# A change to a kernel

A Trainium2 kernel in raw Bass. Each change is traced through the code before it is run; then its result is given, and at the end why.

## The inputs

From the reference program:

~~~python
kernel_name = 'mk_gps_d2_gnn_r16_1bb50b'
~~~

The reference program's inputs, by name, type and shape:

~~~text
x: float32 [3125, 256]
src: int32 [100000]
dst: int32 [100000]
L0_gnn_W: float32 [256, 256]
L0_gnn_att_src: float32 [4, 64]
L0_gnn_att_dst: float32 [4, 64]
L0_gnn_bias: float32 [256]
L0_mix_ln1_g: float32 [256]
L0_mix_ln1_b: float32 [256]
L0_mix_Wx: float32 [256, 256]
L0_mix_bx: float32 [256]
L0_mix_Wq: float32 [32, 4]
L0_mix_Wk: float32 [32, 4]
L0_mix_Wv: float32 [32, 32]
L0_mix_Wo: float32 [256, 256]
L0_mix_bo: float32 [256]
L0_mix_ln2_g: float32 [256]
L0_mix_ln2_b: float32 [256]
L0_mix_W1: float32 [256, 1024]
L0_mix_b1: float32 [1024]
L0_mix_W2: float32 [1024, 256]
L0_mix_b2: float32 [256]
L0_ffn_Wr: float32 [256, 8]
L0_ffn_br: float32 [8]
L0_ffn_ln_g: float32 [8, 256]
L0_ffn_ln_b: float32 [8, 256]
L0_ffn_W1: float32 [8, 256, 1024]
L0_ffn_b1: float32 [8, 1024]
L0_ffn_W2: float32 [8, 1024, 256]
L0_ffn_b2: float32 [8, 256]
L1_gnn_W1: float32 [256, 512]
L1_gnn_a_src1: float32 [4, 128]
L1_gnn_a_dst1: float32 [4, 128]
L1_gnn_b1: float32 [512]
L1_gnn_W2: float32 [512, 512]
L1_gnn_a_src2: float32 [4, 128]
L1_gnn_a_dst2: float32 [4, 128]
L1_gnn_b2: float32 [512]
L1_gnn_W3: float32 [512, 256]
L1_gnn_a_src3: float32 [1, 256]
L1_gnn_a_dst3: float32 [1, 256]
L1_gnn_b3: float32 [256]
L1_gnn_M1: float32 [256, 256]
L1_gnn_mb1: float32 [256]
L1_gnn_M2: float32 [256, 128]
L1_gnn_mb2: float32 [128]
L1_gnn_M3: float32 [128, 256]
L1_gnn_mb3: float32 [256]
L1_mix_w_qkv: float32 [1536, 256]
L1_mix_w_out: float32 [256, 512]
L1_mix_b_out: float32 [256]
L1_ffn_sW1: float32 [256, 256]
L1_ffn_sb1: float32 [256]
L1_ffn_sW2: float32 [256, 128]
L1_ffn_sb2: float32 [128]
L1_ffn_sW3: float32 [128, 256]
L1_ffn_sb3: float32 [256]
L1_ffn_eW1: float32 [4, 256, 128]
L1_ffn_eb1: float32 [4, 128]
L1_ffn_eW2: float32 [4, 128, 64]
L1_ffn_eb2: float32 [4, 64]
L1_ffn_eW3: float32 [4, 64, 256]
L1_ffn_eb3: float32 [4, 256]
L1_ffn_gW: float32 [256, 4]
L1_ffn_gb: float32 [4]
~~~

## The kernel

This version passes the check below. Parts that the changes do not touch are left out, as marked.

~~~python
from contextlib import ExitStack
import concourse.bass as bass
from concourse import mybir
ALU = mybir.AluOpType
ACT = mybir.ActivationFunctionType
AX_X = mybir.AxisListType.X
F32 = mybir.dt.float32
BF16 = mybir.dt.bfloat16
I32 = mybir.dt.int32
ds = bass.ds
N = 3125
R = 125
T = N // R
U = 5
D = 256
P = 128
# ... lines 17 to 23 left out
class Stage:
    def __init__(self, nc, name):
        self.nc, self.name, self.ctx, self.sems = nc, name, ExitStack(), []
# ... lines 27 to 29 left out
    def sb(self, name, shape, dt=F32):
        return self.ctx.enter_context(self.nc.sbuf_tensor(f"{self.name}_{name}", shape, dt))
    def ps(self, name, banks):
        return self.ctx.enter_context(self.nc.psum_tensor(f"{self.name}_{name}", [P, banks, 512], F32))
    def sem(self, name):
        h = self.nc.alloc_semaphore(f"{self.name}_{name}")
        self.sems.append(h)
        return h
# ... lines 38 to 44 left out
def tile_dma(eng, dst, src, sem):
    eng.dma_start(dst[0:CUT], src[0:CUT]).then_inc(sem, 16)
    eng.dma_start(dst[CUT:R], src[CUT:R]).then_inc(sem, 16)
# ... lines 48 to 60 left out
NW = N // W5
CAP = 256
ALIGN = 32
EDGES = 100000
EP = EDGES // R
# ... lines 66 to 74 stand in the diff
        wu = s.sb("wu", [R, EP])
        qb = s.sb("qb", [R, EP, 2])
# ... lines 77 to 83 left out
        loaded, coded, stored = s.sem("loaded"), s.sem("coded"), s.sem("stored")
        hot, counted, summed, prefix = s.sem("hot"), s.sem("counted"), s.sem("summed"), s.sem("prefix")
        spent, joined, copies_out, padded = s.sem("spent"), s.sem("joined"), s.sem("copies_out"), s.sem("padded")
        block = s.block()
        @block.sync
        def _(sp):
            sp.dma_start(srci[:], m.src.rearrange("(p c) -> p c", p=R)).then_inc(loaded, 16)
            sp.dma_start(dsti[:], m.dst.rearrange("(p c) -> p c", p=R)).then_inc(loaded, 16)
            sp.wait_ge(joined, 1)
            for k in range(COPIES):
                at = k * COPY_ROWS * CAP + CAP - ALIGN * k
                sp.dma_start(m.QV[at:at + EDGES].rearrange("(p c) -> p c", p=R), edge[:]).then_inc(copies_out, 16)
            sp.wait_ge(coded, 1)
            sp.dma_start(m.QB[0:EDGES].rearrange("(p c) k -> p c k", p=R), qb[:]).then_inc(stored, 16)
            sp.dma_start(m.QB[EDGES:EDGES + CAP].rearrange("(p c) k -> p c k", p=P), pad[:]).then_inc(stored, 16)
            sp.wait_ge(summed, 3)
# ... lines 100 to 105 stand in the diff
            for k in range(COPIES):
                begin, end = k * COPY_ROWS * CAP, (k + 1) * COPY_ROWS * CAP
                at = begin + CAP - ALIGN * k
                for x in (m.QV[begin:at], m.QV[at + EDGES:end]):
                    act.dma_start(x.rearrange("(p c) -> p c", c=8), padv[0:x.shape[0] // 8, :]).then_inc(copies_out, 16)
        @block.vector
        def _(dve):
# ... lines 113 to 120 left out
            nc.vector.scalar_tensor_tensor(out=edge[:], in0=dstf[:], scalar=float(N), in1=srcf[:], op0=ALU.mult, op1=ALU.add).then_inc(joined, 1)
# ... lines 122 to 138 left out
            nc.vector.tensor_reduce(hist[:], psh[0:25, :, 0:25].rearrange("p n b -> p b n"), AX_X, ALU.add).then_inc(summed, 1)
            dve.wait_ge(prefix, 1)
            nc.vector.tensor_reduce(base[:], psh[0:25, 0, 0:25], AX_X, ALU.add)
            nc.vector.tensor_copy(histT[:], psh[0:25, 1, 0:25]).then_inc(summed, 1)
# ... lines 143 to 148 stand in the diff
            with pe.Fori(0, 4) as i:
                for par in range(2):
# ... lines 151 to 158 left out
            nc.tensor.transpose(psh[0:25, 1, 0:25], hist[:], m.ident[0:25, 0:25]).then_inc(prefix, 1)
            pe.wait_ge(summed, 2)
# ... lines 161 to 169 stand in the diff
        rel, b = s.sb("rel", [R, G, CAP]), s.sb("b", [R, G, CAP])
        ge0, inside = s.sb("ge0", [R, G, CAP]), s.sb("inside", [R, G, CAP])
        cnt = s.sb("cnt", [R, 1])
        off, offw, fives = s.sb("off", [P, R]), s.sb("offw", [P, R]), s.sb("fives", [P, T])
        pst, pss = s.ps("pst", G), s.ps("pss", 1)
        loaded, ready, turned, summed, total, copied = [s.sem(x) for x in ("loaded", "ready", "turned", "summed", "total", "copied")]
        block = s.block()
# ... lines 177 to 183 stand in the diff
            rows = m.QV.rearrange("(r e) -> r e", e=CAP)
            for g in range(G):
                nc.gpsimd.indirect_dma_start(out=win[:, g, :], out_offset=None, in_=rows,
                                             in_offset=bass.IndirectOffsetOnAxis(ap=at[:, g:g + 1], axis=0)).then_inc(loaded, 16)
        @block.vector
        def _(dve):
# ... lines 190 to 196 left out
            nc.vector.scalar_tensor_tensor(out=at[:], in0=row8[:], scalar=1.0 - COPIES * COPY_ROWS, in1=row0[:], op0=ALU.mult, op1=ALU.add).then_inc(at_ready, 1)
# ... lines 198 to 202 left out
            nc.vector.tensor_scalar(offw[:], m.pcol[:, 0:1].to_broadcast([P, R]), 1.0 / QW, None, ALU.mult)
            nc.vector.drain()
            nc.vector.tensor_tensor(offw[:], m.iota[:, 0:R], offw[:], ALU.subtract)
            nc.vector.scalar_tensor_tensor(out=off[:], in0=m.pcol[:, 0:1].to_broadcast([P, R]), scalar=1.0 - T / QW, in1=off[:], op0=ALU.mult, op1=ALU.add)
            nc.vector.drain()
            for op in (ALU.add, ALU.subtract):
# ... lines 209 to 216 stand in the diff
            nc.vector.drain()
# ... lines 218 to 220 left out
            flat = "p g e -> p (g e)"
            nc.vector.tensor_scalar(ge0[:].rearrange(flat), rel[:].rearrange(flat), 0.0, None, ALU.is_ge)
            nc.vector.drain()
            nc.vector.scalar_tensor_tensor(out=inside[:].rearrange(flat), in0=rel[:].rearrange(flat), scalar=float(QW),
                                           in1=ge0[:].rearrange(flat), op0=ALU.is_lt, op1=ALU.mult)
            nc.vector.drain()
            nc.vector.tensor_reduce(cnt[:], inside[:].rearrange(flat), AX_X, ALU.add).then_inc(summed, 1)
            dve.wait_ge(total, 1)
# ... lines 229 to 234 stand in the diff
                    for c in range(2):
                        last = nc.tensor.transpose(pst[:, g, (2 * j + c) * R:(2 * j + c + 1) * R], x[:, g, c * P:(c + 1) * P], m.ident[0:R, 0:R])
                last.then_inc(turned, 1)
            pe.wait_ge(summed, 1)
# ... lines 239 to 257 stand in the diff
            numbers = steps.unsqueeze(1).to_broadcast([P, PAIRS, R, 2])
            def lowered(t):
                dve.wait_ge(both_ready, t + 1)
                nc.vector.tensor_tensor(nl[:, t % 2], nl[:, t % 2], ln[:, t % 2], ALU.subtract).then_inc(nl_ready, 1)
            for t in range(T):
                if t > 1:
                    dve.wait_ge(full, (t - 1) * 7)
                for c in range(2):
                    for oh, c0 in ((ohq, 0), (ohb, 2)):
                        code = K[:, c0 + c, t, :].rearrange("p (x y) -> p x y", y=2).unsqueeze(2).to_broadcast([P, PAIRS, R, 2])
                        last = nc.vector.tensor_tensor(oh[:, t % 2, c], code, numbers, ALU.is_equal)
# ... lines 269 to 274 stand in the diff
            for t in range(T):
                pe.wait_ge(hot, t + 1)
                for j, windows in JOBS:
# ... lines 278 to 280 left out
                    nc.tensor.matmul(ps[0:R, j, 0:nw * R], own[:, t, :], ownw[:, w0:w0 + nw, :].rearrange("p w b -> p (w b)"), start=True, stop=False)
# ... lines 282 to 287 left out
        def _(act):
# ... lines 289 to 291 left out
            for t in range(T):
                if t > 1:
                    act.wait_ge(nl_out[t % 2], (t // 2) * 32)
                for j, windows in JOBS:
# ... lines 296 to 298 left out
                    nc.scalar.activation(ln[:, t % 2, w0:w0 + nw, :], counted, ACT.Ln, bias=neg[:, 1:2])
                    nc.scalar.activation(nl[:, t % 2, w0:w0 + nw, :], counted, ACT.Relu, bias=neg[:, 0:1], scale=-NEG).then_inc(free, 1)
                nc.scalar.drain().then_inc(both_ready, 1)
        @block.sync
        def _(sp):
# ... lines 304 to 312 stand in the diff
        e = s.sb("e", [P, 2, 2])
        relq = s.sb("relq", [P, T, 2])
        ohb, ohq = s.sb("ohb", [P, 2, R], BF16), s.sb("ohq", [P, T, 2, QW], BF16)
        nl, ln = s.sb("nl", [R, T, R]), s.sb("ln", [R, T, R])
        off, offw, ownw, neg = s.sb("off", [R, 1]), s.sb("offw", [R, R]), s.sb("ownw", [R, T, R]), s.sb("neg", [R, 2])
        tcol, own = s.sb("tcol", [R, T]), s.sb("own", [R, T])
        ps = s.ps("ps", 7)
        loaded, hot, full, added, zeroed = [s.sem(x) for x in ("loaded", "hot", "full", "added", "zeroed")]
        starts_in, counted, logged, finished, out = [s.sem(x) for x in ("starts_in", "counted", "logged", "finished", "out")]
        block = s.block()
# ... lines 323 to 326 left out
        def dve_part(dve):
# ... lines 328 to 343 left out
            with dve.Fori(0, T) as t:
# ... lines 345 to 363 left out
                flat = "p w b -> p (w b)"
                nc.vector.scalar_tensor_tensor(out=nl[:].rearrange(flat), in0=ownw[:].rearrange(flat), scalar=own[:, ds(t, 1)],
                                               in1=nl[:].rearrange(flat), op0=ALU.mult, op1=ALU.add).then_inc(counted, 1)
                dve.wait_ge(logged, t + 1)
                nc.vector.tensor_tensor(nl[:], nl[:], ln[:], ALU.subtract).then_inc(finished, 1)
# ... lines 369 to 374 left out
        def pe_part(pe):
            with pe.Fori(0, T) as t:
                with pe.Fori(0, BLOCKS) as r:
                    pe.wait_ge(hot, t * BLOCKS + r + 1)
                    for j, windows in JOBS:
                        for x, w in enumerate(windows):
                            for c in range(2):
# ... lines 382 to 387 stand in the diff
            with sp.Fori(0, T) as t:
                with sp.Fori(0, BLOCKS) as r:
                    wait_apart(sp, s.tick, added, t * BLOCKS + r + 1)
                    wait_apart(sp, s.tick, zeroed, t + 1)
                    at = sp.snap(r * CAP)
                    sp.dma_start(e[:], m.QB[ds(at, CAP)].rearrange("(p c) k -> p c k", p=P)).then_inc(loaded, 16)
# ... lines 394 to 397 left out
        def _(sp):
            either(sp, sp_part)
        @block.vector
        def _(dve):
            either(dve, dve_part)
        @block.scalar
        def _(act):
            either(act, act_part)
        @block.tensor
        def _(pe):
            either(pe, pe_part)
class Stats:
    def __init__(self, nc, s, mean, rstd, again=None):
        self.nc, self.mean, self.rstd, self.again = nc, mean, rstd, again
        self.st = s.sb("st", [R, T, 6])
        self.half, self.var, self.std, self.eps = s.sb("half", [R, T]), s.sb("var", [R, T]), s.sb("std", [R, T]), s.sb("eps", [R, 1])
        self.var_ready, self.std_ready = s.sem("var_ready"), s.sem("std_ready")
    def take(self, t, row):
        self.nc.vector.bn_stats(self.st[:, t, :], row)
    def finish(self, dve):
        nc, mean, half, var, st = self.nc, self.mean, self.half, self.var, self.st
# ... lines 419 to 438 left out
    def root(self, act):
        for n in range(1 if self.again is None else 2):
            act.wait_ge(self.var_ready, n + 1)
            self.nc.scalar.activation(self.std[:], self.var[:], ACT.Sqrt, bias=self.eps[:, 0:1]).then_inc(self.std_ready, 1)
def stage_stats(nc, name, rows, mean, rstd, rows_in=None, again=None):
# ... lines 444 to 446 left out
        sums = Stats(nc, s, mean, rstd, again)
        block = s.block()
        @block.vector
        def _(dve):
            if rows_in is not None:
                dve.wait_ge(rows_in, 32)
            for t in range(T):
                sums.take(t, rows[:, t, :])
            sums.finish(dve)
        @block.scalar
        def _(act):
            sums.root(act)
def stage_norm(nc, m, name, rows, mean, rstd, outT, out_rows=None, affine=None):
    with Stage(nc, name) as s:
        xn = s.sb("xn", [R, U, D])
        ps = s.ps("ps", U)
        normed, turned, free = s.sem("normed"), s.sem("turned"), s.sem("free")
        kept, loaded = s.sem("kept"), s.sem("loaded")
        if affine is not None:
            gb = s.sb("gb", [P, 4])
        block = s.block()
# ... lines 468 to 518 left out
        wt, bt = s.sb("w", [P, KC, MC * P]), s.sb("b", [P, MC])
        ps = s.ps("ps", 2 * MC)
        loaded, full, free = s.sem("loaded"), s.sem("full"), s.sem("free")
        block = s.block()
        @block.sync
        def _(sp):
            sp.dma_start(wt[:], w.rearrange("(c p) n -> p c n", p=P)).then_inc(loaded, 16)
            sp.dma_start(bt[:], bias).then_inc(loaded, 16)
# ... lines 527 to 549 left out
    def __init__(self, nc, s, sources, outs, readers, setup=None):
# ... lines 551 to 554 left out
        self.ps = s.ps("ps", 3 * len(outs))
# ... lines 556 to 595 left out
def stage_gat_project(nc, m, g, feed, KC, w, att_s, att_d, bias, AL, HX, kept=None, ahead=None, folds=None):
    H, F, HF = g.heads, g.feat, g.heads * g.feat
    PARTS = max(HF // 256, 1)
    HP, WP = H // PARTS, HF // PARTS
    SC = 2 * H // PARTS
# ... lines 601 to 606 left out
            att, prod = s.sb("att", [P, 2, HF]), s.sb("prod", [P, 2, HF])
        bt = s.sb("bt", [R, HF])
        xs = s.sb("xs", [P, U, KC, R])
        ps = s.ps("ps", 3 * PARTS)
        loaded, folded, bias_in = s.sem("loaded"), s.sem("folded"), s.sem("bias_in")
# ... lines 612 to 614 left out
            rows, pst = s.sb("rows", [R, U, KC * P]), s.ps("pst", 2)
            rows_in, turned = [s.sem(f"rows_in{k}") for k in range(U)], s.sem("turned")
        block = s.block()
# ... lines 618 to 729 left out
def stage_gat_attend(nc, m, g, AL, HX, OUT, X=None, spare=None):
    H, F, HG = g.heads, g.feat, min(g.heads, 2)
    PASSES, UT, BODY = H // HG, HG * T, HG * TURN
    LOOPED = 4 if HG == 2 else 3
    W = HG * F
    with Stage(nc, g.name + "a") as s:
        als, nl = s.sb("als", [R, H, N]), s.sb("nl", [R, 2, N])
# ... lines 737 to 745 left out
        spread, als_ready = s.sem("spread"), s.sem("als_ready")
# ... lines 747 to 751 left out
        block = s.block()
# ... lines 753 to 1006 left out
    def __init__(self, name, heads, feat, out):
        self.name, self.heads, self.feat, self.out = name, heads, feat, out
def graph_attention(nc, m, g, AL, HX, OUT, X=None, spare=None):
# ... lines 1010 to 1018 left out
        loaded, turned, left_in, right_in = s.sem("loaded"), s.sem("turned"), s.sem("left_in"), s.sem("right_in")
        first, first_out, second, second_out, third, added = [s.sem(n) for n in ("first", "first_out", "second", "second_out", "third", "added")]
        sums = Stats(nc, s, mean, rstd)
        NGR = len(FOURS)
        block = s.block()
# ... lines 1024 to 1026 left out
        def _(sp):
            sp.dma_start(w1[:], a["L1_gnn_M1"].rearrange("(c p) n -> p c n", p=P)).then_inc(loaded, 16)
            sp.dma_start(b1[:], a["c_mb1"]).then_inc(loaded, 16)
            sp.dma_start(w2[:], a["L1_gnn_M2"].rearrange("(c p) n -> p c n", p=P)).then_inc(loaded, 16)
            sp.dma_start(b2[:], a["c_mb2"]).then_inc(loaded, 16)
            sp.dma_start(w3[:], a["L1_gnn_M3"]).then_inc(loaded, 16)
# ... lines 1033 to 1116 left out
def stage_add_row(nc, name, vectors, X, more=None):
    with Stage(nc, name) as s:
        vt = s.sb("v", [R, len(vectors), D])
        loaded = s.sem("loaded")
        block = s.block()
        @block.sync
        def _(sp):
            for j, v in enumerate(vectors):
                sp.dma_start(vt[:, j, :], v.partition_broadcast(R)).then_inc(loaded, 16)
# ... lines 1126 to 1135 left out
    def __init__(self, nc, s, m, q, K, rows, X):
        self.nc, self.m, self.q, self.K, self.rows, self.X = nc, m, q, K, rows, X
        self.n = sum(x.shape[0] for _, x in rows)
        self.right, self.qT = s.sb("right", [self.n, D]), s.sb("qT", [K + 1, 3, 4 * R])
        self.pst, self.pso = s.ps("pst", 2), s.ps("pso", 4)
        self.loaded, self.ones_set, self.turned = s.sem("right_in"), s.sem("ones_set"), s.sem("q_turned")
        self.moved, self.full, self.free = s.sem("q_moved"), s.sem("sum_full"), s.sem("sum_free")
# ... lines 1143 to 1148 left out
        nc, K = self.nc, self.K
# ... lines 1150 to 1176 left out
    def add(self, dve, tiles=range(T)):
# ... lines 1178 to 1183 left out
        block = s.block()
        @block.sync
        def _(sp):
            sm.load(sp)
        @block.gpsimd
        def _(pool):
            sm.ones(nc.gpsimd)
        @block.tensor
        def _(pe):
            sm.multiply(pe)
        @block.scalar
        def _(act):
            sm.move(act)
        @block.vector
        def _(dve):
            sm.add(dve)
def stage_mix(nc, m, a, MIX, XN, mean, rstd, ahead, ahead_in):
    KR, HEADS, DH = 4, 8, 32
# ... lines 1202 to 1210 left out
            ps = s.ps("ps", 6)
# ... lines 1212 to 1215 left out
            def _(sp):
                sp.dma_start(wo[:], a["L0_mix_Wo"].rearrange("(c p) n -> p c n", p=P)).then_inc(loaded, 16)
                sp.wait_ge(loaded, 16)
# ... lines 1219 to 1246 left out
            def _(act):
                act.wait_ge(step, 2)
                nc.scalar.activation(q, q, ACT.Exp).then_inc(ex, 1)
                act.wait_ge(step, 4)
                nc.scalar.activation(k, k, ACT.Exp).then_inc(ex, 1)
# ... lines 1252 to 1275 left out
            def _(sp):
                sm.load(sp)
                for dst, src in ahead:
                    sp.dma_start(dst, src).then_inc(ahead_in, 16)
            @block.gpsimd
            def _(pool):
                sm.ones(nc.gpsimd)
            @block.tensor
            def _(pe):
                sm.multiply(pe)
            @block.scalar
            def _(act):
                sm.move(act)
                sums.root(act)
            @block.vector
            def _(dve):
                for t in range(T):
                    sm.add(dve, [t])
                    nc.vector.drain()
                    sums.take(t, XN[:, t, :])
                sums.finish(dve)
def stage_norm_logits(nc, m, name, rows, mean, rstd, outT, w, b, E, PR, kept=None):
    RINGS = 4
    with Stage(nc, name) as s:
        wt, bt = s.sb("w", [P, 2, E]), s.sb("b", [R, E])
        xn = s.sb("xn", [R, RINGS, D]) if kept is None else None
        ps, psl = s.ps("ps", RINGS), s.ps("psl", 1)
        loaded, normed, turned, copied, full = [s.sem(n) for n in ("loaded", "normed", "turned", "copied", "full")]
        block = s.block()
# ... lines 1305 to 1307 left out
        def _(sp):
            sp.dma_start(wt[:], w.rearrange("(c p) e -> p c e", p=P)).then_inc(loaded, 16)
            sp.dma_start(bt[:], b.partition_broadcast(R)).then_inc(loaded, 16)
# ... lines 1311 to 1342 left out
        def _(act):
            for t in range(T):
                act.wait_ge(turned, t + 1)
                nc.scalar.activation(outT[:, :, t * R:(t + 1) * R], ps[:, t % RINGS, 0:2 * R].rearrange("p (c n) -> p c n", c=2), ACT.Copy).then_inc(copied, 1)
class GateMath:
    def __init__(self, nc, s, PR, E, second_softmax, GATE, PICK=None):
        self.nc, self.PR, self.E, self.second_softmax, self.GATE, self.PICK = nc, PR, E, second_softmax, GATE, PICK
        self.red, self.cmp, self.rank = s.sb("red", [R, T]), s.sb("cmp", [R, T, E]), s.sb("rank", [R, T, E])
        self.step, self.ex = s.sem("gate_step"), s.sem("gate_ex")
# ... lines 1352 to 1356 left out
    def compute(self, dve):
        nc, PR, E, GATE, PICK = self.nc, self.PR, self.E, self.GATE, self.PICK
        wide = [R, T, E]
        drain = nc.vector.drain
# ... lines 1361 to 1391 left out
        if self.second_softmax:
            nc.vector.tensor_reduce(self.red[:], PR, AX_X, ALU.max)
            drain()
            nc.vector.tensor_tensor(PR, PR, self.spread(self.red[:]), ALU.subtract).then_inc(self.step, 1)
# ... lines 1396 to 1400 left out
def stage_gates(nc, m, name, PR, E, GATE, PICK, ahead, ahead_in):
    with Stage(nc, name) as s:
        gm = GateMath(nc, s, PR, E, False, GATE, PICK)
        block = s.block()
        @block.sync
        def _(sp):
            for dst, src in ahead:
                sp.dma_start(dst, src).then_inc(ahead_in, 16)
        @block.vector
        def _(dve):
            gm.compute(dve)
# ... lines 1412 to 1442 stand in the diff
            nc.gpsimd.memset(MIX[:, :, W:W + 1], 1.0)
        @block.vector
# ... lines 1445 to 1485 stand in the diff
        def _(pe):
            def turn(t):
# ... lines 1488 to 1490 left out
                for c in range(2):
                    last = nc.tensor.transpose(pst[:, t % 2, c * R:(c + 1) * R], XN[:, t, c * P:(c + 1) * P], m.ident[0:R, 0:R])
                last.then_inc(turned, 1)
            def products(t):
                pe.wait_ge(copied, t + 1)
                if t >= RINGS:
                    for out in (mix_out, gat_out, score_out):
                        pe.wait_ge(out, t - RINGS + 1)
                for to, right, n in ((psm, wm, W), (psg, wg, HF + SC)):
# ... lines 1500 to 1532 stand in the diff
                    act.wait_ge(full, t - XS + 1)
                nc.scalar.activation(xs[:, t % XS].rearrange("p c n -> p (c n)"), pst[:, t % 2, 0:2 * R], ACT.Copy).then_inc(copied, 1)
# ... lines 1535 to 1537 left out
def stage_dense_product(nc, m, a, w1, w2, w_in, ROWS_, mean, rstd, X, layers):
    MH, JOBS_, GROUPS_, XR = 8, 16, T // U, U + 1
    with Stage(nc, "mlp") as s:
        s.sems.append(w_in)
        gb, b1, b2 = s.sb("gb", [P, 4]), s.sb("b1", [P, MH]), s.sb("b2", [R, D])
# ... lines 1543 to 1547 left out
        for n, (w, att_s, att_d, fold_to) in enumerate(layers):
            kc, hf = fold_to.shape[1], w.shape[1]
            wt, att, arrived = s.sb(f"fold_w{n}", [P, kc, hf]), s.sb(f"fold_att{n}", [P, 2, hf]), s.sem(f"fold_in{n}")
            folding.append((wt, att, arrived, w, att_s, att_d, fold_to))
        prod = s.sb("prod", [P, 2, 512])
        block = s.block()
        @block.sync
        def _(sp):
            for dst, src in ((gb[:], a["c_ln2"]), (b1[:], a["c_mlp_b1"][:, 0, :]), (b2[:], a["L0_mix_b2"].partition_broadcast(R))):
                sp.dma_start(dst, src).then_inc(small_in, 16)
            for wt, att, arrived, w, att_s, att_d, _ in folding:
                sp.dma_start(wt[:], w.rearrange("(c p) n -> p c n", p=P)).then_inc(arrived, 16)
                for x, v in enumerate((att_s, att_d)):
                    sp.dma_start(att[:, x, :], v.rearrange("h f -> (h f)").partition_broadcast(P)).then_inc(arrived, 16)
        @block.vector
        def _(dve):
            def fold(n, c):
                wt, att, arrived, _, _, _, fold_to = folding[n]
                heads, hf = fold_to.shape[2] // 2, wt.shape[2]
# ... lines 1567 to 1660 left out
NT = 2 * N // ET + 8
# ... lines 1662 to 1664 left out
def stage_route(nc, m, XN, AGAIN, GATE, PICK, TOKEN, PLACE, WGT, EID):
    E = 8
# ... lines 1667 to 1674 left out
        ps, psi = s.ps("ps", 2), s.ps("psi", 1)
        counted, normed, placed, listed, rows_out = [s.sem(x) for x in ("counted", "normed", "placed", "listed", "rows_out")]
        block = s.block()
        flat, byexpert = "p e t -> p (e t)", "p e t -> p t e"
        @block.sync
        def _(sp):
            for k in range(T // U):
                sp.wait_ge(normed, k + 1)
                tile_dma(sp, m.XR[k * U * R:(k + 1) * U * R].rearrange("(t p) d -> p t d", p=R), XN[:, k * U:(k + 1) * U, :], rows_out)
            sp.wait_ge(rows_out, 32 * (T // U))
        @block.scalar
        def _(act):
            for t in range(T):
                last = nc.scalar.activation(XN[:, t, :], XN[:, t, :], ACT.Identity, scale=AGAIN[:, t:t + 1])
                if t % U == U - 1:
                    last.then_inc(normed, 1)
# ... lines 1691 to 1795 left out
        x_in, sm_in = [[s.sem(f"{x}{p}") for p in range(IN)] for x in ("x_in", "sm_in")]
        wa_in = [s.sem(f"wa_in{p}") for p in range(3)]
        turned, xe_ready, h_full, h_ready, y_full, y_ready = [s.sem(n) for n in ("turned", "xe_ready", "h_full", "h_ready", "y_full", "y_ready")]
        block = s.block()
# ... lines 1800 to 1917 left out
        sums = Stats(nc, s, mean, rstd)
        sm = SmallProduct(nc, s, m, GATE.rearrange("p e t -> p t e"), E, [(0, b2)], X)
        block = s.block()
# ... lines 1921 to 1923 left out
        def _(sp):
            sm.load(sp)
            for x in y_out:
                sp.wait_ge(x, 16 * (NT // 2))
            for k, g in enumerate(groups):
                for c in range(2):
                    tile_dma(sp, yb[:, c, g, :], results[:, c, g, :], y_in[k])
        @block.gpsimd
        def _(pool):
            sm.ones(nc.gpsimd)
        @block.tensor
        def _(pe):
            sm.multiply(pe)
        @block.scalar
        def _(act):
            sm.move(act)
            sums.root(act)
# ... lines 1941 to 1962 left out
            both, eps = s.sb("both", [R, 2, HEADS]), s.sb("eps", [R, 1])
            ps, psd = s.ps("ps", 6), s.ps("psd", 1)
            rows, rows_in = s.sb("rows", [R, 2, D]), s.sem("rows_in")
            loaded, centred, full, free, v_free, squared, var_ready, std_ready, k_ready, v_ready, dotted = [
                s.sem(n) for n in ("loaded", "centred", "full", "free", "v_free", "squared", "var_ready", "std_ready", "k_ready", "v_ready", "dotted")]
            block = s.block()
            @block.sync
            def _(sp):
                for c in range(2):
                    sp.dma_start(wkv[:, c], a["w_kvT"][c * P:(c + 1) * P]).then_inc(loaded, 16)
                for j, v in enumerate(vectors):
                    sp.dma_start(rows[:, j, :], v.partition_broadcast(R)).then_inc(rows_in, 16)
# ... lines 1975 to 2045 left out
                def root(t):
                    act.wait_ge(var_ready, t + 1)
                    nc.scalar.activation(std[:, t % 2, :], var[:, t % 2, :], ACT.Sqrt, bias=eps[:, 0:1], scale=1.0 / DH).then_inc(std_ready, 1)
# ... lines 2049 to 2056 left out
            ps, psw = s.ps("ps", PAIRS), s.ps("psw", 2)
            loaded, full, moved, done = s.sem("loaded"), s.sem("full"), s.sem("moved"), s.sem("done")
            block = s.block()
            @block.sync
            def _(sp):
                sp.dma_start(wq[:], a["w_q"].rearrange("(c p) n -> p c n", p=P)).then_inc(loaded, 16)
                sp.dma_start(wo[:], a["w_outT"].rearrange("(c p) n -> p c n", p=P)).then_inc(loaded, 16)
# ... lines 2064 to 2074 left out
            def _(act):
                for x in range(PAIRS):
                    act.wait_ge(full, x + 1)
                    nc.scalar.activation(mo[:, x, :], ps[:, x, 0:D], ACT.Copy).then_inc(moved, 1)
                act.wait_ge(done, 1)
                nc.scalar.activation(WEFF, psw[:, :, 0:D], ACT.Copy)
def stage_rows_add(nc, m, name, parts, X, KEEP=None, kept=None):
    with Stage(nc, name) as s:
        loaded = s.sem("loaded")
# ... lines 2084 to 2091 left out
        block = s.block()
# ... lines 2093 to 2103 left out
        def _(pool):
            rp.stage(pool)
        @block.tensor
        def _(pe):
            rp.multiply(pe)
        @block.vector
        def _(dve):
            def add(i, k, t):
                xt = cols(X[:, ds(t, 1), :])
                return nc.vector.tensor_tensor(xt, xt, rp.psum(k, 0), ALU.add)
            rp.read(dve, add)
def stage_last_ffn(nc, m, a, xT, PR, X, OUT):
    E = 4
    with Stage(nc, "ffn") as s:
        w1, w2, w3 = s.sb("w1", [P, 2, 2 * P]), s.sb("w2", [P, 2, P]), s.sb("w3", [P, D])
        e1, e2, e3 = s.sb("e1", [P, E, 2, P]), s.sb("e2", [P, E, 64]), s.sb("e3", [64, E, D])
        b1, b2, c1, c2 = s.sb("b1", [P, 2]), s.sb("b2", [P, 1]), s.sb("c1", [P, E]), s.sb("c2", [64, E])
# ... lines 2121 to 2128 left out
        block = s.block()
# ... lines 2130 to 2139 left out
        YS = U * (E + 1)
# ... lines 2141 to 2159 left out
        def _(pool):
            nc.gpsimd.memset(gT[:], 1.0).then_inc(ones_set, 1)
# ... lines 2162 to 2260 left out
def build(nc, a, out):
    m = Machine()
    m.src, m.dst = a["src"], a["dst"]
# ... lines 2264 to 2272 left out
    with ExitStack() as ctx:
        def sb(name, shape, dt=F32, c=ctx):
            return c.enter_context(nc.sbuf_tensor(name, shape, dt))
# ... lines 2276 to 2278 left out
        at = [0]
        def take(n):
            at[0] += n
            return C[:, at[0] - n:at[0]]
# ... lines 2283 to 2285 left out
        x_rows = a["x"].rearrange("(t p) d -> p t d", p=R)
        WA = {1: sb("WA1", [P, 2, 8])[:], 2: sb("WA2", [P, 4, 8])[:], 3: sb("WA3", [P, 4, 2])[:]}
        AL, ROWS = sb("AL", [R, 2 * 4, T])[:], sb("HX", [P, T * 4 * (P + 1)])[:]
        def rows_of(g):
            return ROWS[0:R, 0:T * g.heads * (g.feat + 1)].rearrange("p (t h f) -> p t h f", t=T, h=g.heads)
        with ExitStack() as cx:
            X = sb("X", [R, T, D], F32, cx)[:]
            MEAN, RSTD = sb("MEAN", [R, T], F32, cx)[:], sb("RSTD", [R, T], F32, cx)[:]
            x_in = nc.alloc_semaphore("x_in")
            with Stage(nc, "load") as s:
                loaded = s.sem("loaded")
                block = s.block()
                @block.sync
# ... lines 2299 to 2319 stand in the diff
            graph_attention(nc, m, g0, AL, rows_of(g0), None, X, ROWS[0:R, T * 4 * 65:T * 4 * 65 + 2 * N])
            with ExitStack() as c:
                GATE, PICK = sb("GATE0", [R, 8, T], F32, c)[:], sb("PICK", [R, 8, T], F32, c)[:]
                TOKEN, PLACE, WGT = sb("TOKEN", [P, NT], I32, c)[:], sb("PLACE", [P, NT], I32, c)[:], sb("WGT", [P, NT], F32, c)[:]
                EID, AGAIN = sb("EID", [1, NT], I32, c)[:], sb("AGAIN", [R, T], F32, c)[:]
                w2 = a["L0_ffn_W2"].rearrange("e (c p) n -> p e c n", p=P)
                w_in = nc.alloc_semaphore("moe_w_in")
                WB0, WB1 = ROWS[:, 0:8 * 6 * D].rearrange("p (e c n) -> p e c n", e=8, c=6), sb("WB1", [P, 8, 2, D], F32, c)[:]
                ahead = [(WB0[:, e], w2[:, e, 0:6]) for e in range(8)] + [(WB1[:, e], w2[:, e, 6:8]) for e in range(8)]
                with ExitStack() as c1:
                    XN, XT = sb("XN1", [R, T, D], F32, c1)[:], sb("XT1", [P, 2, N], F32, c1)[:]
                    stage_stats(nc, "st3", X, MEAN, RSTD, None, AGAIN)
                    PR = sb("PR0", [R, T, 8], F32, c1)[:]
# ... lines 2333 to 2339 left out
            with ExitStack() as c:
                XT, WEFF = sb("XT2", [P, 2, N], F32, c)[:], sb("WEFF", [P, 2, D], F32, c)[:]
# ... lines 2342 to 2349 left out
        with ExitStack() as c:
            X = sb("X2", [R, T, D], F32, c)[:]
            MEAN, RSTD = sb("MEAN2", [R, T], F32, c)[:], sb("RSTD2", [R, T], F32, c)[:]
# ... lines 2353 to 2358 left out
            XT, PR = sb("XT3", [P, 2, N], F32, c)[:], sb("PR1", [R, T, 4], F32, c)[:]
# ... lines 2360 to 2381 left out
        rows = slice(32 * h, 32 * h + 32)
# ... lines 2383 to 2404 left out
~~~

## The check

Each version is built for the chip and then run in the instruction-level simulator with its race detector on. The run must end, and the outputs must be finite and agree with the reference within bounds. A version can fail by a data race, a semaphore race, a deadlock, NaN or inf, wrong values, a read of memory that it has not written, or a refusal by the build. The simulator fills memory that was never written with NaN and refuses most reads of bytes that still belong to an earlier tile.

## Change 1, to the kernel above

~~~diff
--- before.py
+++ after.py
@@ -66,9 +66,10 @@
 QW = W5 * T
 COPIES = CAP // ALIGN
 COPY_ROWS = (EDGES + 2 * CAP + CAP - 1) // CAP
-def stage_edge_codes(nc, m):
+def stage_edge_codes(nc, m, X, x_rows, x_in, sums):
     HB = EP // 8
     with Stage(nc, "codes") as s:
+        s.sems.append(x_in)
         srci, dsti = s.sb("srci", [R, EP], I32), s.sb("dsti", [R, EP], I32)
         srcf, dstf = s.sb("srcf", [R, EP]), s.sb("dstf", [R, EP])
         hi, win = s.sb("hi", [R, EP]), s.sb("win", [R, EP])
@@ -100,6 +101,10 @@
             sp.dma_start(m.LO, lo[:]).then_inc(stored, 16)
             sp.wait_ge(stored, 48)
             sp.wait_ge(copies_out, 16 * 3 * COPIES)
+        @block.gpsimd
+        def _(pool):
+            pool.wait_ge(loaded, 32)
+            tile_dma(pool, X, x_rows, x_in)
         @block.scalar
         def _(act):
             act.wait_ge(padded, 1)
@@ -143,6 +148,9 @@
             dve.wait_ge(prefix, 2)
             nc.vector.drain()
             nc.vector.tensor_scalar(lo[:], psh[0:25, 2, 0:25], base[:, 0:1], None, ALU.add).then_inc(summed, 1)
+            dve.wait_ge(x_in, 32)
+            for t in range(STATS_FIRST):
+                sums.take(t, X[:, t, :])
         @block.tensor
         def _(pe):
             pe.sem_inc(spent, 2)
@@ -161,9 +169,36 @@
             nc.tensor.matmul(psh[0:25, 2, 0:25], histT[:], m.below[0:25, 0:25], start=True, stop=True).then_inc(prefix, 1)
 TE = T + 1
 PAIRS = TE // 2
-def stage_keys(nc, m, K, own, ownw, steps, X, x_rows, x_in):
-    G = NW // R
+STATS_FIRST = 20
+class Prepared:
+    def __init__(self, W1, ROWS, H, F, W):
+        flat, self.H, self.F, self.W = W1.rearrange("p a n -> p (a n)"), H, F, W
+        HF, SC = H * F, 2 * H
+        at = [0]
+        def take(x, n):
+            at[0] += n
+            return x[:, at[0] - n:at[0]]
+        self.wm, self.wg = [take(flat, 2 * n).rearrange("p (x n) -> p x n", x=2) for n in (W, HF + SC)]
+        self.bm, self.bt = take(flat, W)[0:R], take(flat, HF)[0:R]
+        at[0] = 0
+        self.wx, self.wb, self.plain, self.att, self.prod = [take(ROWS, 2 * n).rearrange("p (x n) -> p x n", x=2) for n in (D, W, W, HF, HF)]
+        self.spread = take(ROWS, 4 * R).rearrange("p (x n) -> p x n", x=4)
+    def fold(self, nc):
+        HF, SC = self.H * self.F, 2 * self.H
+        for c in range(2):
+            for x in range(2):
+                nc.vector.tensor_tensor(self.prod[:, x, :], self.wg[:, c, 0:HF], self.att[:, x, :], ALU.mult)
+            nc.vector.drain()
+            nc.vector.tensor_reduce(self.wg[:, c, HF:HF + SC], self.prod.rearrange("p x (h f) -> p (x h) f", h=self.H), AX_X, ALU.add)
+            nc.vector.drain()
+def stage_keys(nc, m, a, K, own, ownw, steps, X, sums, pre):
+    G, W, HF = NW // R, pre.W, pre.H * pre.F
     with Stage(nc, "keys") as s:
+        s.sems.extend(sums.sems)
+        gb, bx = s.sb("gb", [P, 4]), s.sb("bx", [P, 2])
+        mix_in, gat_in = s.sem("mix_in"), s.sem("gat_in")
+        joined, copied_plain, spread_ready, bias_full = [s.sem(n) for n in ("joined", "copied_plain", "spread_ready", "bias_full")]
+        psj = s.ps("psj", 2)
         win, first = s.sb("win", [R, G, CAP]), s.sb("first", [R, 1])
         lo, lof, at = s.sb("lo", [R, G], I32), s.sb("lof", [R, G]), s.sb("at", [R, G], I32)
         row0, row8, lo_in, at_ready = s.sb("row0", [R, G]), s.sb("row8", [R, G]), s.sem("lo_in"), s.sem("at_ready")
@@ -177,7 +212,14 @@
         @block.sync
         def _(sp):
             sp.dma_start(lo[:], m.LO.rearrange("u v -> (u v)").rearrange("(g p o) -> p g o", p=R, o=1), allow_slow_non_contiguous=True).then_inc(lo_in, 16)
-            tile_dma(sp, X, x_rows, x_in)
+            for dst, src in ((pre.wx, a["c_WxT"].rearrange("(c p) n -> p c n", p=P)), (pre.wb, a["c_mixw"].rearrange("(c p) n -> p c n", p=P)),
+                             (gb[:], a["c_ln1"]), (bx[:], a["c_bx"])):
+                sp.dma_start(dst, src).then_inc(mix_in, 16)
+            sp.dma_start(pre.wg[:, :, 0:HF], a["L0_gnn_W"].rearrange("(c p) n -> p c n", p=P)).then_inc(gat_in, 16)
+            for x, v in enumerate((a["L0_gnn_att_src"], a["L0_gnn_att_dst"])):
+                sp.dma_start(pre.att[:, x, :], v.rearrange("h f -> (h f)").partition_broadcast(P)).then_inc(gat_in, 16)
+            sp.dma_start(pre.bt, a["L0_gnn_bias"].partition_broadcast(R)).then_inc(gat_in, 16)
+            sp.wait_ge(gat_in, 64)
         @block.gpsimd
         def _(pool):
             pool.wait_ge(at_ready, 1)
@@ -209,8 +251,19 @@
                 nc.vector.tensor_scalar(off[:], off[:], ROUND, None, op)
                 nc.vector.tensor_scalar(offw[:], offw[:], ROUND, None, op)
                 nc.vector.drain()
+            dve.wait_ge(mix_in, 64)
+            nc.vector.tensor_copy(pre.spread[:, 0:2, :], gb[:, 2:4].unsqueeze(2).to_broadcast([P, 2, R]))
+            nc.vector.tensor_copy(pre.spread[:, 2:4, :], bx[:].unsqueeze(2).to_broadcast([P, 2, R])).then_inc(spread_ready, 1)
             nc.vector.tensor_tensor(own, off[:].unsqueeze(1).to_broadcast([P, T, R]), m.iota[:, 0:T].unsqueeze(2).to_broadcast([P, T, R]), ALU.is_equal)
             nc.vector.tensor_tensor(ownw, offw[:].unsqueeze(1).to_broadcast([P, T, R]), fives[:].unsqueeze(2).to_broadcast([P, T, R]), ALU.is_equal)
+            for t in range(STATS_FIRST, T):
+                sums.take(t, X[:, t, :])
+            dve.wait_ge(joined, 1)
+            for x in range(2):
+                nc.vector.tensor_scalar(pre.wm[:, x, :], psj[:, x, 0:W], gb[:, x:x + 1], None, ALU.mult)
+            sums.finish(dve)
+            dve.wait_ge(bias_full, 1)
+            nc.vector.tensor_copy(pre.bm, pss[0:R, 0, 0:W])
             dve.wait_ge(loaded, 16 * G)
             for g in range(G):
                 nc.vector.tensor_scalar(win[:, g], win[:, g], first[:, 0:1], float(QW * R * R * g), ALU.subtract, ALU.subtract)
@@ -229,6 +282,18 @@
             nc.vector.tensor_scalar(m.flag[:], pss[0:1, 0, 0:1], float(EDGES), None, ALU.not_equal)
         @block.tensor
         def _(pe):
+            pe.wait_ge(mix_in, 64)
+            for x in range(2):
+                for k in range(2):
+                    last = nc.tensor.matmul(psj[:, x, 0:W], pre.wx[:, k, x * P:(x + 1) * P], pre.wb[:, k, :], start=(k == 0), stop=(k == 1))
+            last.then_inc(joined, 1)
+            pe.wait_ge(spread_ready, 1)
+            for k in range(2):
+                nc.tensor.matmul(pss[0:R, 0, 0:W], pre.spread[:, 2 + k, :], pre.wb[:, k, :], start=(k == 0), stop=False)
+            pe.wait_ge(copied_plain, 1)
+            for x in range(2):
+                last = nc.tensor.matmul(pss[0:R, 0, 0:W], pre.spread[:, x, :], pre.plain[:, x, :], start=False, stop=(x == 1))
+            last.then_inc(bias_full, 1)
             pe.wait_ge(ready, 1)
             for g in range(G):
                 for j, x in enumerate((rel, b)):
@@ -239,19 +304,22 @@
             nc.tensor.matmul(pss[0:1, 0, 0:1], cnt[:], m.ones[0:R, 0:1], start=True, stop=True).then_inc(total, 1)
         @block.scalar
         def _(act):
+            act.wait_ge(joined, 1)
+            for x in range(2):
+                last = nc.scalar.activation(pre.plain[:, x, :], psj[:, x, 0:W], ACT.Copy)
+            last.then_inc(copied_plain, 1)
+            sums.root(act)
             for g in range(G):
                 act.wait_ge(turned, g + 1)
                 nc.scalar.activation(K[:, :, g * W5:(g + 1) * W5, 0:T], pst[:, g, 0:4 * R].rearrange("p (j t w) -> p j t w", j=4, t=W5), ACT.Copy)
 JOBS = [(j, range(4 * j, min(4 * j + 4, T))) for j in range(7)]
 TINY = 2.0 ** -60
-def stage_counts(nc, m, K, own, ownw, steps):
+def stage_counts(nc, m, K, own, ownw, steps, nl, ln, nl_out, pre):
     with Stage(nc, "counts") as s:
         ohb, ohq = s.sb("ohb", [P, 2, 2, PAIRS, R, 2], BF16), s.sb("ohq", [P, 2, 2, PAIRS, QW, 2], BF16)
-        nl, ln = s.sb("nl", [R, 2, T, R]), s.sb("ln", [R, 2, T, R])
         ps = s.ps("ps", 7)
         neg = s.sb("neg", [R, 2])
         hot, full, free, both_ready, nl_ready = s.sem("hot"), s.sem("full"), s.sem("free"), s.sem("both_ready"), s.sem("nl_ready")
-        nl_out = [s.sem(f"nl_out{n}") for n in range(2)]
         block = s.block()
         @block.vector
         def _(dve):
@@ -269,6 +337,7 @@
                 last.then_inc(hot, 1)
                 if t > 0:
                     lowered(t - 1)
+            pre.fold(nc)
             lowered(T - 1)
         @block.tensor
         def _(pe):
@@ -304,9 +373,10 @@
             for t in range(T):
                 sp.wait_ge(nl_ready, t + 1)
                 tile_dma(sp, m.NLQ[:, t], nl[:, t % 2], nl_out[t % 2])
-            for n, x in enumerate(nl_out):
-                sp.wait_ge(x, 32 * len(range(n, T, 2)))
-def stage_counts_general(nc, m, wstart_rows):
+def await_counts(sp, nl_out):
+    for n, x in enumerate(nl_out):
+        sp.wait_ge(x, 32 * len(range(n, T, 2)))
+def stage_counts_general(nc, m, wstart_rows, nl_out):
     BLOCKS = (EDGES + CAP - 1) // CAP
     with Stage(nc, "general") as s:
         wstart = s.sb("wstart", [P, NW])
@@ -382,6 +452,7 @@
                                 last = nc.tensor.matmul(ps[0:R, j, x * R:(x + 1) * R], ohq[:, w, c], ohb[:, c], start=(c == 0), stop=(c == 1))
                     last.then_inc(full, 1)
         def sp_part(sp):
+            await_counts(sp, nl_out)
             sp.dma_start(wstart[:], wstart_rows).then_inc(starts_in, 16)
             sp.sem_inc(out, 32)
             sp.sem_inc(added, 1)
@@ -1412,31 +1483,20 @@
         @block.scalar
         def _(act):
             gm.exponential(act, 0)
-def stage_front(nc, m, a, g, X, x_in, mean, rstd, again, XN, AL, HX, MIX):
+def stage_front(nc, m, g, X, nl_out, mean, rstd, again, XN, AL, HX, MIX, pre):
     H, F = g.heads, g.feat
     HF, SC, W = H * F, 2 * H, MIX.shape[2] - 1
     XS, RINGS = 4, 3
     with Stage(nc, "front") as s:
-        s.sems.append(x_in)
-        wg, att, prod, bt = s.sb("wg", [P, 2, HF + SC]), s.sb("att", [P, 2, HF]), s.sb("prod", [P, 2, HF]), s.sb("bt", [R, HF])
-        wx, wb, plain, wm = s.sb("wx", [P, 2, D]), s.sb("wb", [P, 2, W]), s.sb("plain", [P, 2, W]), s.sb("wm", [P, 2, W])
-        gb, bx, spread, bm = s.sb("gb", [P, 4]), s.sb("bx", [P, 2]), s.sb("spread", [P, 4, R]), s.sb("bm", [R, W])
+        s.sems.extend(nl_out)
+        wm, wg, bm, bt = pre.wm, pre.wg, pre.bm, pre.bt
         xs = s.sb("xs", [P, XS, 2, R])
         pst, psm, psg = s.ps("pst", 2), s.ps("psm", RINGS), s.ps("psg", RINGS)
-        mix_in, gat_in, bias_in = s.sem("mix_in"), s.sem("gat_in"), s.sem("bias_in")
-        joined, copied_plain, spread_ready, bias_full, wm_ready, wg_ready = [s.sem(n) for n in ("joined", "copied_plain", "spread_ready", "bias_full", "wm_ready", "wg_ready")]
         normed, turned, copied, full, mix_out, gat_out, score_out = [s.sem(n) for n in ("normed", "turned", "copied", "full", "mix_out", "gat_out", "score_out")]
-        sums = Stats(nc, s, mean, rstd, again)
         block = s.block()
         @block.sync
         def _(sp):
-            for dst, src in ((wx[:], a["c_WxT"].rearrange("(c p) n -> p c n", p=P)), (wb[:], a["c_mixw"].rearrange("(c p) n -> p c n", p=P)),
-                             (gb[:], a["c_ln1"]), (bx[:], a["c_bx"])):
-                sp.dma_start(dst, src).then_inc(mix_in, 16)
-            sp.dma_start(wg[:, :, 0:HF], a["L0_gnn_W"].rearrange("(c p) n -> p c n", p=P)).then_inc(gat_in, 16)
-            for x, v in enumerate((a["L0_gnn_att_src"], a["L0_gnn_att_dst"])):
-                sp.dma_start(att[:, x, :], v.rearrange("h f -> (h f)").partition_broadcast(P)).then_inc(gat_in, 16)
-            sp.dma_start(bt[:], a["L0_gnn_bias"].partition_broadcast(R)).then_inc(bias_in, 16)
+            await_counts(sp, nl_out)
         @block.gpsimd
         def _(pool):
             nc.gpsimd.memset(HX[:, :, :, F:F + 1], 1.0)
@@ -1445,41 +1505,16 @@
         def _(dve):
             def norm(t):
                 nc.vector.tensor_scalar(XN[:, t, :], X[:, t, :], mean[:, t:t + 1], rstd[:, t:t + 1], ALU.subtract, ALU.mult).then_inc(normed, 1)
-            dve.wait_ge(x_in, 32)
-            for t in range(T):
-                sums.take(t, X[:, t, :])
-            dve.wait_ge(mix_in, 64)
-            nc.vector.tensor_copy(spread[:, 0:2, :], gb[:, 2:4].unsqueeze(2).to_broadcast([P, 2, R]))
-            nc.vector.tensor_copy(spread[:, 2:4, :], bx[:].unsqueeze(2).to_broadcast([P, 2, R])).then_inc(spread_ready, 1)
-            sums.finish(dve)
-            nc.vector.drain()
             for t in range(XS):
                 norm(t)
-            dve.wait_ge(joined, 1)
-            for x in range(2):
-                last = nc.vector.tensor_scalar(wm[:, x, :], psm[:, x, 0:W], gb[:, x:x + 1], None, ALU.mult)
-            last.then_inc(wm_ready, 1)
-            dve.wait_ge(gat_in, 48)
-            for c in range(2):
-                for x in range(2):
-                    nc.vector.tensor_tensor(prod[:, x, :], wg[:, c, 0:HF], att[:, x, :], ALU.mult)
-                nc.vector.drain()
-                last = nc.vector.tensor_reduce(wg[:, c, HF:HF + SC], prod[:].rearrange("p x (h f) -> p (x h) f", h=H), AX_X, ALU.add)
-                if c == 0:
-                    nc.vector.drain()
-            last.then_inc(wg_ready, 1)
-            dve.wait_ge(bias_full, 1)
-            nc.vector.tensor_copy(bm[:], psg[0:R, 0, 0:W]).then_inc(wm_ready, 1)
-            nc.vector.drain()
-            dve.wait_ge(bias_in, 16)
             for t in range(T):
                 if t + XS < T:
                     norm(t + XS)
                 dve.wait_ge(full, t + 1)
-                nc.vector.scalar_tensor_tensor(out=MIX[:, t, 0:W], in0=psm[0:R, t % RINGS, 0:W], scalar=again[:, t:t + 1], in1=bm[:],
+                nc.vector.scalar_tensor_tensor(out=MIX[:, t, 0:W], in0=psm[0:R, t % RINGS, 0:W], scalar=again[:, t:t + 1], in1=bm,
                                                op0=ALU.mult, op1=ALU.add).then_inc(mix_out, 1)
                 rows, scores = psg[0:R, t % RINGS, 0:HF], psg[0:R, t % RINGS, HF:HF + SC]
-                nc.vector.tensor_tensor(HX[:, t, :, 0:F], rows.rearrange("p (h f) -> p h f", h=H), bt[:].rearrange("p (h f) -> p h f", h=H),
+                nc.vector.tensor_tensor(HX[:, t, :, 0:F], rows.rearrange("p (h f) -> p h f", h=H), bt.rearrange("p (h f) -> p h f", h=H),
                                         ALU.add).then_inc(gat_out, 1)
                 nc.vector.tensor_scalar(AL[:, 0:SC, t], scores, -1.0, None, ALU.mult).then_inc(score_out, 1)
         @block.tensor
@@ -1500,33 +1535,14 @@
                     for c in range(2):
                         last = nc.tensor.matmul(to[0:R, t % RINGS, 0:n], xs[:, t % XS, c, :], right[:, c, :], start=(c == 0), stop=(c == 1))
                 last.then_inc(full, 1)
-            pe.wait_ge(mix_in, 64)
-            for x in range(2):
-                for k in range(2):
-                    last = nc.tensor.matmul(psm[:, x, 0:W], wx[:, k, x * P:(x + 1) * P], wb[:, k, :], start=(k == 0), stop=(k == 1))
-            last.then_inc(joined, 1)
-            pe.wait_ge(spread_ready, 1)
-            pe.wait_ge(copied_plain, 1)
-            for k in range(2):
-                nc.tensor.matmul(psg[0:R, 0, 0:W], spread[:, 2 + k, :], wb[:, k, :], start=(k == 0), stop=False)
-            for x in range(2):
-                last = nc.tensor.matmul(psg[0:R, 0, 0:W], spread[:, x, :], plain[:, x, :], start=False, stop=(x == 1))
-            last.then_inc(bias_full, 1)
             turn(0)
             turn(1)
-            pe.wait_ge(wm_ready, 2)
-            pe.wait_ge(wg_ready, 1)
             for t in range(T):
                 if t + 2 < T:
                     turn(t + 2)
                 products(t)
         @block.scalar
         def _(act):
-            act.wait_ge(joined, 1)
-            for x in range(2):
-                last = nc.scalar.activation(plain[:, x, :], psm[:, x, 0:W], ACT.Copy)
-            last.then_inc(copied_plain, 1)
-            sums.root(act)
             for t in range(T):
                 act.wait_ge(turned, t + 1)
                 if t >= XS:
@@ -2299,21 +2315,30 @@
                 def _(sp):
                     sp.dma_start(C[:], a["consts"]).then_inc(loaded, 16)
                     sp.wait_ge(loaded, 16)
-            stage_edge_codes(nc, m)
-            with ExitStack() as c:
-                K, steps = sb("K", [P, 4, T, TE], BF16, c)[:], sb("steps", [P, R, 2], BF16, c)[:]
-                own, ownw = sb("own", [P, T, R], BF16, c)[:], sb("ownw", [P, T, R], BF16, c)[:]
-                stage_keys(nc, m, K, own, ownw, steps, X, x_rows, x_in)
-                stage_counts(nc, m, K, own, ownw, steps)
-            stage_counts_general(nc, m, a["c_wstart"])
             g0 = Gat("g0", 4, 64, "relu")
             with ExitStack() as c1:
                 XN, AGAIN = sb("XN0", [R, T, D], F32, c1)[:], sb("AGAIN0", [R, T], F32, c1)[:]
-                W1, W2, mlp_in = sb("W1", [P, 2, 4 * D], F32, c1)[:], sb("W2", [P, 8, D], F32, c1)[:], nc.alloc_semaphore("mlp_w_in")
+                W1 = sb("W1", [P, 2, 4 * D], F32, c1)[:]
+                pre = Prepared(W1, ROWS, g0.heads, g0.feat, 2 * 32 + D)
+                nl = ROWS[0:R, T * 4 * 65:T * 4 * 65 + 2 * N].rearrange("p (k w b) -> p k w b", k=2, w=T)
+                ln = XN.rearrange("p t d -> p (t d)")[:, 0:2 * N].rearrange("p (k w b) -> p k w b", k=2, w=T)
+                nl_out = [nc.alloc_semaphore(f"nl_out{n}") for n in range(2)]
+                with ExitStack() as c:
+                    first = Stage(nc, "sums")
+                    c.enter_context(first.ctx)
+                    sums = Stats(nc, first, MEAN, RSTD, AGAIN)
+                    sums.sems = first.sems
+                    stage_edge_codes(nc, m, X, x_rows, x_in, sums)
+                    K, steps = sb("K", [P, 4, T, TE], BF16, c)[:], sb("steps", [P, R, 2], BF16, c)[:]
+                    own, ownw = sb("own", [P, T, R], BF16, c)[:], sb("ownw", [P, T, R], BF16, c)[:]
+                    stage_keys(nc, m, a, K, own, ownw, steps, X, sums, pre)
+                    stage_counts(nc, m, K, own, ownw, steps, nl, ln, nl_out, pre)
+                stage_counts_general(nc, m, a["c_wstart"], nl_out)
+                W2, mlp_in = sb("W2", [P, 8, D], F32, c1)[:], nc.alloc_semaphore("mlp_w_in")
                 ahead = [(W1, a["L0_mix_W1"].rearrange("(c p) n -> p c n", p=P)), (W2, a["L0_mix_W2"].rearrange("(c p) n -> p c n", p=P))]
                 with ExitStack() as c2:
                     MIX = sb("MIX", [R, T, 2 * 32 + D + 1], F32, c2)[:]
-                    stage_front(nc, m, a, g0, X, x_in, MEAN, RSTD, AGAIN, XN, AL, rows_of(g0), MIX)
+                    stage_front(nc, m, g0, X, nl_out, MEAN, RSTD, AGAIN, XN, AL, rows_of(g0), MIX, pre)
                     stage_mix(nc, m, a, MIX, XN, MEAN, RSTD, ahead, mlp_in)
                 stage_dense_product(nc, m, a, W1, W2, mlp_in, XN, MEAN, RSTD, X,
                                     [(a[f"L1_gnn_W{n}"], a[f"L1_gnn_a_src{n}"], a[f"L1_gnn_a_dst{n}"], WA[n]) for n in (1, 2, 3)])
~~~

### Trace

1. Diff in order.
- Codes: X's DMA moves to the gpsimd queue on `x_in`; the vector engine takes statistics for t = 0..19.
- `Prepared`: carves W1 and ROWS; adds `fold`.
- Keys: `mix_in`, `gat_in`, `joined`, `copied_plain`, `spread_ready`, `bias_full`; PSUM `psj` (2 banks); `pss` reused for a bias product; last five statistics, `finish`, `root`.
- Counts: `nl`, `ln`, `nl_out` come from outside; `pre.fold` added; the final DMA wait goes.
- General: `await_counts` at the top of `sp_part`.
- Front: weight preparation and statistics go; SP awaits `nl_out`.
- Build: XN, AGAIN, W1 allocated earlier; W2 after counts.

2. Does X arrive before it is read? Pool runs `tile_dma(pool, X, x_rows, x_in)`, two DMAs of 16 each. The vector engine does `dve.wait_ge(x_in, 32)`, then takes rows 0..19. Both increments are needed for 32. Keys reads X[:,20..24] in a later stage. `s.sems.append(x_in)` hands the clear to this stage, whose own vector wait has consumed the full count. The exit code of Stage is left out.

3. Do the carved regions fit and stay apart? H=4, F=64, HF=256, SC=8, W=320. W1 has 2·1024 = 2048 columns: wm 640, wg 528, bm 320, bt 256, total 1744. ROWS has 25·4·129 = 12900: wx 512, wb 640, plain 640, att 512, prod 512, spread 500, total 3316. `nl` is 6500..12750 on R partitions, clear of 3316. `ln` takes 6250 of XN's 6400. HX covers 0..6500, disjoint from `nl`. All shapes agree.

4. SBUF: counts loses two 25000-byte tiles and gains XN (25600) and W1 (8192), so it shrinks. Keys, general and codes gain about 33.8 KB. Keys' visible large tiles, with ROWS 51600, X and XN 51200, W1 8192, K/own/ownw/steps about 18200 and five 5120-byte windows, come near 155 KB. Codes and the constants are partly left out, so their totals cannot be formed.

5. PSUM in keys: the K copy splits 4·R = 500 as j=4, t=25, w=W5, so W5 = 5, NW = 625, G = 5. pst 5 + pss 1 + psj 2 = 8 banks, exactly the capacity. One product is 320 fp32 = 1280 B, inside a bank.

6. Statistics object: `first` enters only its ExitStack, yet `sb` and `sem` use just that and the list. It is entered on `c` before K, so the later tiles leave first. `s.sems.extend(sums.sems)` gives var_ready and std_ready to keys. The body of `finish` is left out; `stage_stats` calls it straight after `take`, the same shape as here with two more instructions between.

7. Deadlock in keys? PE: mix_in 64, joined, spread_ready, copied_plain, bias_full, then ready. ACT: joined, copied_plain, `root`, then `turned`. DVE: mix_in, spread_ready, joined, `finish` against `root`, bias_full, then loaded and ready. No engine needs a later item of another: copied_plain precedes `root`, and spread_ready precedes `dve.wait_ge(joined, 1)`. The indirect loads depend on at_ready, issued earlier on DVE. No cycle.

8. pss: the bias group starts at k=0 with `start=True`; its other three matmuls have `start=False`. No other start enters that bank before `bias_full`. DVE copies it to bm, and the later count product waits `summed`, incremented by DVE after that copy with drains between. Ordered.

9. psj: who reads it, and in what order? ACT after `act.wait_ge(joined, 1)` copies psj[:, 0] and psj[:, 1] to plain. DVE after `dve.wait_ge(joined, 1)` multiplies the same two banks into wm. In the removed front, `sums.finish(dve)` came before this read, and its std_ready came from ACT after the plain copies. Now finish comes after, and copied_plain is awaited by PE only, reaching DVE through bias_full, too late. So the two reads have no ordering edge. The Trainium skill's PSUM page says reads against reads in one bank and quadrant collide when simultaneous.

10. Can those reads meet in time? Both engines start from mix_in. PE makes four matmuls, then ACT copies two 320-column rows. DVE meanwhile does two 250-column spread copies, `own` and `ownw` of 3125 elements each, and five bn_stats of 256. Two 3125-element passes at 0.96 GHz alone cost about 6.5 µs at one element per cycle. ACT needs roughly 0.5 µs per row, plus perhaps a 1.3 µs table load (about 2.7 µs with its drain), after PE's products. DVE most likely reads after ACT is done. The reads change no bytes, so values are unaffected; only a detector that treats unordered PSUM reads as a conflict objects. This stays open.

11. The fold: `gat_in` 64 is awaited by SP inside keys, so wg, att and bt are present in counts. For c=0, two products, drain, reduce into columns 256..263, drain; c=1 repeats. The reuse of prod is behind a drain. Those columns are written nowhere else before front.

12. nl_out: t=0,2,..,24 gives 13·32 = 416, t odd 12·32 = 384. ACT's wait at t=2 is 32 on slot 0, and DMA 2 cannot start until nl_ready 3, itself after ACT's write; at t=24 it is 384. The totals are awaited in general, when taken, before its DMAs, and in front always. Between, the SBUF source 6500..12750 is untouched: front writes HX in 0..6500. `ln` holds no DMA, and its last DVE reader belongs to counts, before front's norm. Front's `s.sems.extend(nl_out)` clears after SP's wait.

13. Front: wm, wg, bm, bt, mean, rstd and again all come from earlier stages, so the removed waits wm_ready, wg_ready and bias_in have no remaining partner. psm and psg no longer carry the joined product and the bias product, so products(0) starts clean; ring waits begin at t = 3 as printed. `stage_mix` later DMAs over W1, after front has used pre.

14. Weighing: arithmetic, spaces, semaphores and DMA lifetimes close. The riskiest access is the vector read of psj beside ACT's read; no line orders it, but both only read and the vector engine's own work puts it well after. It closes only by that timing. The forecast is a pass, with a PSUM bank conflict as the main alternative.

Verdict before the run: it passes the check (chance of passing: 64 in 100).

### Result

The version failed with a data race.

~~~text
PsumBankConflict: PSUM bank conflict (core 0): Activation READ(keys_psj) and the earlier DVE READ(keys_psj) both use PSUM bank 0, partitions 0-31, and nothing orders them: the earlier instruction is DVE instruction #91 and engine Activation is only synchronized with DVE instructions through #60.
Prior Instruction I-568 : DVE TensorScalarPtr wait:S[keys_joined]>=1 out=[dt.float32@W1_set:[[2048, 128], [1, 320]]] in=[dt.float32@keys_psj_set:[[1024, 128], [1, 320]], dt.float32@keys_gb_set:[[4, 128], [1, 1]]] op0=AluOpType.mult reverse0=False op1=AluOpType.bypass reverse1=False apply_transpose=False is_tensor_scalar_addr=False is_scalar_tensor_tensor=False is_tensor_tensor_scan=False negate_second_output=False 
Current Instruction I-652 : ACT Activation wait:S[keys_joined]>=1 out=[dt.float32@HX_set+1152:[[12900, 128], [1, 320]]] in=[dt.float32@keys_psj_set:[[1024, 128], [1, 320]], 0, 1, 0] func=ActivationFunctionType.Copy 
~~~

## Trying a fix

Step 9 found this fault. In the message, Current I-652 is the ACT copy of `psj[:, 0]` into `pre.plain`, and Prior I-568 is the DVE multiply of it into `pre.wm`. Both wait only on `joined`; #91 is the DVE read, and ACT is synchronized only through #60.

~~~diff
--- before.py
+++ after.py
@@ -259,5 +259,5 @@
             for t in range(STATS_FIRST, T):
                 sums.take(t, X[:, t, :])
-            dve.wait_ge(joined, 1)
+            dve.wait_ge(copied_plain, 1)
             for x in range(2):
                 nc.vector.tensor_scalar(pre.wm[:, x, :], psj[:, x, 0:W], gb[:, x:x + 1], None, ALU.mult)
~~~

`copied_plain` rises on the second ACT copy, so both `psj` banks have been read before DVE starts; it also implies `joined`. ACT needs only `joined` for those copies, and PE raises that from `mix_in` alone, so no cycle forms. No count or space changes. The remaining risk is a hidden second fault, in the left-out body of `finish`, in the early `nl_out` handover or in the space totals of codes and the constants. A pass is likelier than not. Chance of passing: 83 in 100.

The patched version passed the check.

The run confirms that `dve.wait_ge(copied_plain, 1)` closes the reported pair and that the earlier wait brings no deadlock; the patched version was not run on a chip. It cures the fault, because the DVE read now follows the second ACT copy. The patch gives up any overlap of the two engines' reads of `psj`. Another way would be for ACT to wait for the DVE reads.

## Why change 1 failed

The deciding rule stands in the message and in the Trainium skill's PSUM page: two different engines in one bank and quadrant need ordering, reads against reads included.

On a chip the page reports overlapping ScalarE and VectorE reads raising `PSUM_COLLISION`, mostly with wrong data. Whether these two reads would overlap in time is not run; nothing excludes it.

Before the change, `sums.finish(dve)` preceded the read of `psm`; its waits are left out, so that protection is likely rather than shown.

The trace in hindsight. Steps 9 and 10 found the pair, the lost order and the page's rule; the verdict in step 14 set them aside on timing. Step 10 argued that "DVE most likely reads after ACT is done" and that "values are unaffected". The first is a timing estimate, not an edge, and the check has a race detector that asks for order; its message even lists the DVE read as the earlier of the two. The second contradicts the same PSUM page, which says colliding readers mostly get wrong data. With no edge between the two readers of one bank, the printed lines settled it as a failure.

Step 5 swapped two axes: the printed copy has `t=W5`, so t is 5 and w is 25. Its W5 = 5 and its bank count still hold.

Step 10's clause that "only a detector that treats unordered PSUM reads as a conflict objects" is false as well: the page reports the collision of such reads on hardware when they overlap. Step 14's "but both only read" repeats the same mistake.

To carry over. When two engines access one PSUM bank and quadrant, even if both only read, look for an edge between the two accesses themselves; a semaphore that both wait on does not give one. When a statement that waited on the other engine is moved behind the access, that edge goes with it, and estimated timing does not replace it.
